# A change to a kernel

A Trainium2 kernel in raw Bass. Each change is traced through the code before it is run; then its result is given, and at the end why.

## The inputs

From the reference program:

~~~python
kernel_name = 'mk_seq_postln_d1_jaxref_r4_55e439'
~~~

The reference program's inputs, by name, type and shape:

~~~text
L0_attn_x: float32 [2, 2048, 256]
L0_attn_Wq: float32 [1024, 256]
L0_attn_Wk: float32 [1024, 256]
L0_attn_Wv: float32 [256, 256]
L0_attn_Wdl: float32 [192, 256]
L0_attn_Wdt: float32 [16, 256]
L0_attn_Wout: float32 [256, 256]
L0_attn_A_log: float32 [16]
L0_attn_dt_bias: float32 [16]
L0_attn_Lp: float32 [16, 12]
L0_attn_ln_g: float32 [256]
L0_attn_ln_b: float32 [256]
L0_ffn_wf: float32 [256, 256]
L0_ffn_uf: float32 [256, 256]
L0_ffn_bf: float32 [256]
L0_ffn_wi: float32 [256, 256]
L0_ffn_ui: float32 [256, 256]
L0_ffn_bi: float32 [256]
L0_ffn_wc: float32 [256, 256]
L0_ffn_uc: float32 [256, 256]
L0_ffn_bc: float32 [256]
L0_ffn_wo: float32 [256, 256]
L0_ffn_uo: float32 [256, 256]
L0_ffn_bo: float32 [256]
L0_ffn_in_c: float32 [256]
~~~

## The kernel

This version passes the check below. Parts that the changes do not touch are left out, as marked.

~~~python
import numpy as np
import concourse.bass as bass
from concourse import mybir
from contextlib import ExitStack
P = 128
F32 = mybir.dt.float32
F32R = mybir.dt.float32r
ALU = mybir.AluOpType
ACT = mybir.ActivationFunctionType
AX = mybir.AxisListType
H = 16
LV = 12
NL = LV + 1
NT = 4096
NC = NT // P
CB = 16
NSG = NC // 2
NG = 4 * NC
NEG = -1.0e30
LN2_64 = 64.0 * float(np.log(2.0))
# ... lines 21 to 39 stand in the diff
        n = s + 13 - d
# ... lines 41 to 49 left out
    sg, j = (s + 9) // 8, (s + 9) % 8
    return [(sg, j)] if 1 <= sg < NSG else []
def chunk_at(s, d):
    return (s - d) // 4 if s >= d and (s - d) % 4 == 0 and (s - d) // 4 < NC else None
# ... lines 54 to 58 left out
        ci, cc = s // 4, (s // 4) % CB
# ... lines 60 to 65 left out
    for sg, j in token_jobs(s):
        if j == 3:
            out += [("cgt", sg, 0)]
    for sg, j in token_jobs(s):
# ... lines 70 to 72 left out
MISC = {}
for _s in STEPS:
    for _job in misc_jobs(_s):
        MISC[_job] = (len(MISC) % 2, len(MISC) // 2)
INTER = {ci: n for n, ci in enumerate([c for c in range(NC) if c % CB])}
STATE = {ci: n for n, ci in enumerate([c for c in range(NC) if c % CB < CB - 1])}
# ... lines 79 to 93 left out
YUSE = {u: n for n, u in enumerate([u for u in UNITS if u[0] == "t" or (u[0] == "o" and u[1] < 16)])}
# ... lines 95 to 101 left out
def program(nc, x, xT, wqk, wtok, wout, wffn, cst, bcv, fv, out):
    ctx = ExitStack()
    with ctx:
        def sb(name, shape, dt=F32):
            return ctx.enter_context(nc.sbuf_tensor(name, shape, dt))
# ... lines 107 to 124 stand in the diff
        lr1 = sb("lr1", [P, 1])
        rs1 = sb("rs1", [P, 1])
# ... lines 127 to 136 left out
        def sb1(name, shape, dt=F32):
            return first.enter_context(nc.sbuf_tensor(name, shape, dt))
        xH, xL = [[sb1(f"{n}{i}", [P, 2, 256], F32R) for i in range(2)] for n in ("xH", "xL")]
# ... lines 140 to 165 stand in the diff
        zr = [sb1(f"zr{i}", [P, 256]) for i in range(2)]
# ... lines 167 to 169 left out
        c1 = [sb(f"c1{i}", [P, 2, 512]) for i in range(2)]
# ... lines 171 to 174 left out
        ident = cs[:, C_ID:C_ID + 128]
# ... lines 176 to 178 left out
        w0 = [t[:, :, :].rearrange("p m t -> p (m t)") for t in (QT[1], KT[1])]
        def kt(ap):
# ... lines 181 to 192 stand in the diff
        a_wh, a_xh, a_ea, a_qk = sem("a_wh"), sem("a_xh"), sem("a_ea"), sem("a_qk")
        a_u, a_l1, a_lw, a_ln = sem("a_u"), sem("a_l1"), sem("a_lw"), sem("a_ln")
        a_dv, a_dec, a_coef = sem("a_dv"), sem("a_dec"), sem("a_coef")
        a_e, a_sd, a_yt = sem("a_e"), sem("a_sd"), sem("a_yt")
# ... lines 197 to 208 stand in the diff
        def wcol(n, mt=None):
            return slice(256 * n + 128 * mt, 256 * n + 128 * mt + 128) if mt is not None else slice(256 * n, 256 * n + 256)
        block = ctx.enter_context(nc.Block())
        @block.sync
        def _(e):
            def load_xt(sg):
# ... lines 215 to 222 stand in the diff
                    e.dma_start(w0[k][:, c], kt(wqk)[:, k, c]).then_inc(l_wq[i], 16)
            load_xt(1)
            for sg in range(NSG):
                e.dma_start(xs[:, 2 * sg:2 * sg + 2, :], xv[:, 2 * sg:2 * sg + 2, :]).then_inc(l_x[sg], 16)
# ... lines 227 to 247 left out
        def _(e):
            def mm(o, a, b, start=True, stop=True):
                return e.matmul(o, a, b, start=start, stop=stop)
            def tr(o, i):
                return e.transpose(o, i, ident)
            def mm3(o, aH, aL, bH, bL, start, stop):
# ... lines 254 to 301 stand in the diff
                c, b = ci % 2, (ci // 2) % 2
                for n in range(2):
                    m, u = MISC["keys", ci, n]
                    if u:
                        e.wait_ge(m_free[m], u)
                    for q in range(4):
                        t = tr(MB[m][:, 128 * q:128 * q + 128], KT[b][:, 4 * n + q, 128 * c:128 * c + 128])
                    t.then_inc(p_kt, 1)
            def inter(ci):
                cc, c, b = ci % CB, ci % 2, (ci // 2) % 2
                nb = cc.bit_length()
                e.wait_ge(a_sd, 2 * (STATE[ci - 1] + 1))
                for e2 in range(2):
                    m, u = MISC["inter", ci, e2]
                    e.wait_ge(m_free[m], u)
                    for p in range(4):
                        t = mm(MB[m][:, 128 * p:128 * p + 32 * nb], QT[b][:, 4 * e2 + p, 128 * c:128 * c + 128],
                               Sd[:, 4 * e2 + p, :, 0:16 * nb])
                    t.then_inc(p_in, 1)
            def state(ci):
                sg, c, b = ci // 2, ci % 2, (ci // 2) % 2
                m, u = MISC["state", ci, 0]
                e.wait_ge(m_free[m], u)
                km, ku = MISC["keys", ci, 0]
                e.wait_ge(m_free[km], ku + 1)
                km, ku = MISC["keys", ci, 1]
                e.wait_ge(m_free[km], ku + 1)
                e.wait_ge(d_vw, sg + 1)
                for p in range(8):
                    t = mm(MB[m][:, 32 * p:32 * p + 32], Kt[:, 128 * p:128 * p + 128], Vw[b][:, c, 32 * p:32 * p + 32])
                t.then_inc(p_st, 1)
            def out_proj(ci):
# ... lines 334 to 351 stand in the diff
                for c in range(2):
                    m, u = MISC["tok", sg, c]
# ... lines 354 to 359 left out
            def project(sg, j):
# ... lines 361 to 372 left out
                for i in range(2):
                    c = slice(128 * (m0 + i), 128 * (m0 + i) + 128)
                    for k in range(2):
                        t = mm3(Q[:, 256 * i:256 * i + 256], wH[:, k, c], wL[:, k, c], xH[b][:, k, :], xL[b][:, k, :],
# ... lines 377 to 384 stand in the diff
                    for k in range(2):
                        t = mm3(B, c0H[:, k, :], c0L[:, k, :], wH[:, k, c], wL[:, k, c], k == 0, k == 1)
                t.then_inc(p_b0, 1)
            def turn_block(blk, t):
                e.wait_ge(d_x2, 16 * t + 4 * blk + 4)
                for k in range(2):
# ... lines 391 to 401 stand in the diff
                    y.then_inc(p_turn, 1)
# ... lines 403 to 423 left out
            def outputs(n):
# ... lines 425 to 446 left out
                                wH[:, k, wcol(WO)], wL[:, k, wcol(WO)], k == 0, k == 1)
# ... lines 448 to 469 stand in the diff
                for sg, j in project_jobs(s):
# ... lines 471 to 484 left out
        def _(e):
            def act(o, i, f, **kw):
                return e.activation(o, i, f, **kw)
# ... lines 488 to 498 left out
            def project(sg, j):
# ... lines 500 to 506 left out
                if sg == 1 and j == 0:
# ... lines 508 to 514 stand in the diff
                    act(KT[b][:, m0 - 8:m0 - 6, :], src, ACT.Copy).then_inc(a_qk, 1)
            def tokens(sg, j):
                b = sg % 2
                if j == 0:
                    for c in range(2):
                        m, u = MISC["tok", sg, c]
                        e.wait_ge(d_pre, 2 * sg + c + 1)
# ... lines 522 to 530 stand in the diff
                    e.wait_ge(a_u, sg + 1)
                    act(t3[:, :, :], t2[:, :, :], ACT.Ln, bias=1.0).then_inc(a_l1, 1)
# ... lines 533 to 537 left out
                if j == 4:
                    e.wait_ge(d_ll, sg + 1)
                    if sg >= 2:
                        m, u = MISC["state", max(c for c in STATE if c < 2 * sg - 2), 0]
                        e.wait_ge(m_free[m], u + 1)
                        e.wait_ge(d_zr, INTER[2 * sg - 3] + 1)
                    if sg >= 1:
                        e.wait_ge(d_vw, sg)
# ... lines 546 to 567 stand in the diff
                    e.wait_ge(p_kt, 2 * ci + n + 1)
                    if ci - 1 in STATE and n == 0:
                        e.wait_ge(p_st, STATE[ci - 1] + 1)
                    act(Kt[:, 512 * n:512 * n + 512], MB[m][:, :], ACT.Copy).then_inc(m_free[m], 1)
            def state(ci):
                nx = (ci % CB + 1).bit_length()
                if ci in MERGE:
                    e.wait_ge(d_S, MERGE[ci] + 1)
                else:
                    m, u = MISC["state", ci, 0]
                    e.wait_ge(m_free[m], u + 1)
                if ci == 0:
                    e.wait_ge(g_sd0, 1)
                if ci in INTER:
                    e.wait_ge(p_in, 2 * INTER[ci] + 2)
                for e2 in range(2):
                    r = slice(64 * e2, 64 * e2 + 64)
# ... lines 585 to 596 stand in the diff
                    e.wait_ge(p_proj, 8 * NSG)
                act(wH[:, :, wcol(n)], xt[n % 3][:, :, :], ACT.Copy).then_inc(a_wf, 1)
# ... lines 599 to 637 left out
            e.wait_ge(l_wt, 16)
            act(wtH[:, :, :], wt0, ACT.Copy).then_inc(a_wh, 1)
            split_x(0)
# ... lines 641 to 648 stand in the diff
                    split_wq(2 * (s + 15))
# ... lines 650 to 658 left out
                if 0 <= s < NG and s % 4 == 0:
# ... lines 660 to 666 stand in the diff
                for u in units_at(s):
# ... lines 668 to 674 left out
        def _(e):
            made = 0
            def tt(o, a, b, op):
                return e.tensor_tensor(o, a, b, op)
            def stt(o, a, s, b, op0, op1):
                return e.scalar_tensor_tensor(out=o, in0=a, scalar=s, in1=b, op0=op0, op1=op1)
            def split_x(sg):
                e.wait_ge(a_xh, sg + 1)
                if sg >= 2:
# ... lines 684 to 696 stand in the diff
                nb = cc.bit_length()
                n = 8 * nb * 16
# ... lines 699 to 718 left out
                for e2 in range(2):
                    m, u = MISC["inter", ci, e2]
# ... lines 721 to 728 stand in the diff
                cc, sg, c, b = ci % CB, ci // 2, ci % 2, (ci // 2) % 2
                nb, z = cc.bit_length(), ((cc + 1) & -(cc + 1)).bit_length() - 1
# ... lines 731 to 760 left out
            def out_proj(ci):
                nonlocal made
# ... lines 763 to 769 stand in the diff
                e.wait_ge(d_own, made)
                e.bn_aggr(mv1[:, :], st1[:, :]).then_inc(d_mv1, 1)
            def normalise(ci):
                nonlocal made
# ... lines 774 to 783 stand in the diff
                e.bn_stats(st2[:, :], x1[:, :]).then_inc(d_own, 1)
                made += 1
                e.wait_ge(d_own, made)
                e.bn_aggr(mv2[:, :], st2[:, :]).then_inc(d_mv2, 1)
# ... lines 788 to 790 left out
            def tokens(sg, j):
# ... lines 792 to 798 left out
                if j == 1:
# ... lines 800 to 803 left out
                    stt(t1[:, :, :], pre[:, :, :], -1.0, pre[:, :, :], ALU.mult, ALU.max).then_inc(d_abs, 1)
                if j == 2:
                    e.wait_ge(a_u, sg + 1)
# ... lines 807 to 817 stand in the diff
                    made += 1
                if j == 8:
                    e.wait_ge(d_own, made)
                    stt(t3[:, :, :], pre[:, :, :], 0.0, t3[:, :, :], ALU.max, ALU.add).then_inc(d_own, 1)
                    made += 1
                    sp4 = t3[:, :, :].rearrange("p c (h l) -> p c h l", l=NL)
# ... lines 824 to 830 stand in the diff
                if j == 3:
                    m, u = MISC["cgt", sg, 0]
# ... lines 833 to 860 stand in the diff
                        m, u = MISC["tok", sg, c]
                        e.wait_ge(m_free[m], u + 1)
# ... lines 863 to 891 stand in the diff
                tt(d1, banks[1][:, 0:256].rearrange("p (n t) -> p n t", t=128), bc(ident, 1, 2), ALU.mult).then_inc(d_own, 1)
# ... lines 893 to 950 left out
            def out_norm(n):
# ... lines 952 to 957 left out
                e.tensor_scalar(xs[:, n, :], xs[:, n, :], mv3[:, n, 0:1], rs3[:, n:n + 1], ALU.subtract,
                                ALU.mult).then_inc(d_out, 1)
            e.wait_ge(a_wh, 1)
            tt(wtL[:, :, :], wt0, wtH[:, :, :], ALU.subtract).then_inc(d_wl, 1)
# ... lines 962 to 969 stand in the diff
                    i = 2 * (s + 15)
                    c = slice(512 * i, 512 * i + 512)
# ... lines 972 to 988 left out
                if 0 <= s < NG and s % 4 == 1 and s // 4 in INTER:
# ... lines 990 to 1040 stand in the diff
                tt(lr, var, cs[:, C_EPS:C_EPS + 1].broadcast_to([P, n]), ALU.add).then_inc(g_own, 1)
                made += 1
                e.wait_ge(g_own, made)
                tt(rs, lr, cs[:, C_HALF:C_HALF + 1].broadcast_to([P, n]), ALU.pow).then_inc(done, 1)
            def gates(blk, t, mt):
# ... lines 1046 to 1051 left out
                elif blk < 3:
# ... lines 1053 to 1055 left out
                    tt(c2L[y][:, mt, :], gb[mt][1][:, :], c2H[y][:, mt, :], ALU.subtract).then_inc(g_c2l, 1)
            def outputs(n):
                e.wait_ge(a_hh, n + 1)
# ... lines 1059 to 1064 stand in the diff
            for s in STEPS:
# ... lines 1066 to 1078 left out
                for u in units_at(s):
                    if u[0] == "g":
                        gates(*u[1:])
                    elif u[0] == "o":
                        if u[1] < 16:
                            outputs(u[1])
                        if 0 <= u[1] - 1 < 16:
# ... lines 1086 to 1105 stand in the diff
    c = np.zeros((P, C_END), np.float32)
# ... lines 1107 to 1110 left out
    def level(a, b):
# ... lines 1112 to 1130 stand in the diff
def kernel(**a):
# ... lines 1132 to 1140 left out
    fv = np.concatenate([np.stack([f["f_bf"], f["f_bi"], f["f_bc"]], 1).reshape(2, P, 3).transpose(1, 0, 2).reshape(P, 6),
                         f["f_in_c"].reshape(2, P).T], 1)
    data = {
        "x": x,
# ... lines 1145 to 1151 stand in the diff
        "fv": fv,
# ... lines 1153 to 1160 left out
~~~

## The check

Each version is built for the chip and then run in the instruction-level simulator with its race detector on. The run must end, and the outputs must be finite and agree with the reference within bounds. A version can fail by a data race, a semaphore race, a deadlock, NaN or inf, wrong values, a read of memory that it has not written, or a refusal by the build. The simulator fills memory that was never written with NaN and refuses most reads of bytes that still belong to an earlier tile. The race detector takes semaphore waits and drains, with what follows from them, as order. Queue order serves between TensorE's matmuls and transposes, except in the row-tile case below; on another engine it does not order a compute instruction's write after an earlier compute instruction's read, whatever the distance. It also counts as data races, when nothing orders them, two engines on one PSUM bank and 32-partition quadrant, reads included; two matmuls from different row tiles of one tiling mode into one bank and quadrant; and two Pool instructions in which different Q7 cores both read or both write the same 16 partitions, the cores being counted from each operand's start partition. A wait on an engine's compute instruction covers its earlier compute instructions. Most reads of SBUF or PSUM bytes last written under another tensor's name are refused, padding included.

## Change 1, to the kernel above

~~~diff
--- before.py
+++ after.py
@@ -21,19 +21,17 @@
 TINY = 2.0 ** -64
 EPS = 1e-5
 C_TRI, C_ONE, C_ID = 0, 128, 256
-C_MC, C_MF, C_NC, C_NF, C_OWN, C_EPS = 384, 408, 488, 496, 512, 520
-C_HALF, C_END = 521, 522
+C_M8, C_EPS, C_HALF, C_AT, C_CT = 384, 416, 417, 418, 930
+C_END = 1442
 B_LP, B_BI, B_AL, B_G, B_B, B_BO = 0, 208, 416, 432, 688, 944
 B_END = 1200
 WF, WI, WC, UF, UI, UC, WO, UO = range(8)
-def heads_of(g):
-    return [8 * (g // 2) + (g % 2) + 2 * i for i in range(4)]
 def bc(ap, axis, n):
     shape = list(ap.shape)
     shape.insert(axis, n)
     return ap.unsqueeze(axis).broadcast_to(shape)
 STEPS = range(-17, NG + 13)
-FIRST_FFN = NG + 2
+FIRST_FFN = NG + 3
 def token_jobs(s):
     out = []
     for d, j in ((11, 7), (0, 0), (0, 1), (1, 2), (3, 8), (4, 3), (5, 4), (6, 5)):
@@ -107,18 +105,17 @@
         def sem(name):
             return ctx.enter_context(nc.semaphore(name))
         banks = [ctx.enter_context(nc.psum_tensor(f"bank{i}", [P, 512], F32)) for i in range(8)]
-        PB, XB, YB, MB = banks[1:3], banks[3], banks[4:6], banks[6:8]
+        XP, YB, MB = banks[1:5], banks[5], banks[6:8]
         xs = sb("xs", [P, NC, 256])
         wH, wL = [sb(n, [P, 2, 2048], F32R) for n in ("wH", "wL")]
         wtH, wtL = [sb(n, [P, 2, 464], F32R) for n in ("wtH", "wtL")]
         xt = [sb(f"xt{i}", [P, 2, 256]) for i in range(3)]
         wo = sb("wo", [P, 2, 256])
-        cs = sb("cs", [P, C_END])
+        cs = sb("cs", [P, C_CT])
         bv = sb("bv", [P, B_END])
         fvs = sb("fvs", [P, 8])
         yt = sb("yt", [P, 256])
         oo = sb("oo", [P, 256])
-        nn = sb("nn", [P, 256])
         x1 = sb("x1", [P, 256])
         st1 = sb("st1", [P, 6])
         mv1 = sb("mv1", [P, 2])
@@ -140,26 +137,24 @@
         QT = [sb1(f"QT{i}", [P, 8, 256]) for i in range(2)]
         KT = [sb1(f"KT{i}", [P, 8, 256]) for i in range(2)]
         Kt = sb1("Kt", [P, 1024])
-        V = [sb1(f"V{i}", [P, 2, 528]) for i in range(3)]
+        V = [sb1(f"V{i}", [P, 2, 384]) for i in range(3)]
         Vw = [sb1(f"Vw{i}", [P, 2, 256]) for i in range(2)]
         pre = sb1("pre", [P, 2, 208])
-        t1, t2, t3, t4, t5 = [sb1(f"t{i}", [P, 2, 208]) for i in range(1, 6)]
+        t1, t2, t3, t4 = [sb1(f"t{i}", [P, 2, 208]) for i in range(1, 5)]
         ll = sb1("ll", [P, 2, 208])
         eA = sb1("eA", [P, H])
-        gg = sb1("gg", [P, 2, H])
-        cgt = sb1("cgt", [P, 2, 2 * H])
-        ncg = [sb1(f"ncg{i}", [P, 2, H]) for i in range(2)]
+        ng = sb1("ng", [P, 2, 4, 32])
+        cgt = sb1("cgt", [P, 320])
         dcol = sb1("dcol", [P, 2, H])
         dv = sb1("dv", [P, 2, H])
         dec = [sb1(f"dec{i}", [P, 2, 8]) for i in range(2)]
         coef = [sb1(f"coef{i}", [P, 2, H, 4]) for i in range(2)]
-        lfp = sb1("lfp", [P, 1280])
-        lcp = sb1("lcp", [P, 384])
-        Lf = [sb1(f"Lf{i}", [P, H, 16]) for i in range(4)]
-        Lc = [sb1(f"Lc{i}", [P, H, 8]) for i in range(4)]
-        X = [sb1(f"X{i}", [P, 512]) for i in range(3)]
-        E = [sb1(f"E{i}", [P, 512]) for i in range(2)]
-        W = [sb1(f"W{i}", [P, 512]) for i in range(2)]
+        prod = sb1("prod", [P, H, 8, 4])
+        C = sb1("C", [P, 2, H, 32])
+        CT = [sb1(f"CT{i}", [P, 512]) for i in range(2)]
+        AT = [sb1(f"AT{i}", [P, 4, 128]) for i in range(2)]
+        E = sb1("E", [P, H, 128])
+        W = sb1("W", [P, H, 128])
         S = sb1("S", [P, 8, 4, 16])
         Sd = sb1("Sd", [P, 8, 2, 64])
         zt = sb1("zt", [P, 1024])
@@ -181,12 +176,12 @@
             return ap.rearrange("(k p) n -> p k n", p=P)
         xv = x.rearrange("(n p) d -> p n d", p=P)
         ov = out.rearrange("(t n p) d -> p t n d", t=2, p=P)
-        l_wt, l_cst, l_wo, l_out = sem("l_wt"), sem("l_cst"), sem("l_wo"), sem("l_out")
+        l_wt, l_cst, l_wo, l_out, l_c = sem("l_wt"), sem("l_cst"), sem("l_wo"), sem("l_out"), sem("l_c")
         l_wq = [sem(f"l_wq{i}") for i in range(4)]
         l_xt = [sem(f"l_xt{i}") for i in range(3)]
         l_x = [sem(f"l_x{i}") for i in range(NSG)]
         p_tok, p_proj, p_cg = sem("p_tok"), sem("p_proj"), sem("p_cg")
-        p_sc, p_xt, p_y, p_kt = sem("p_sc"), sem("p_xt"), sem("p_y"), sem("p_kt")
+        p_sc, p_x, p_y, p_kt = sem("p_sc"), sem("p_x"), sem("p_y"), sem("p_kt")
         p_in, p_st, p_yt, p_op = sem("p_in"), sem("p_st"), sem("p_yt"), sem("p_op")
         g_v0 = sem("g_v0")
         p_b0, p_turn, p_gate, p_o = sem("p_b0"), sem("p_turn"), sem("p_gate"), sem("p_o")
@@ -197,12 +192,13 @@
         a_wf, a_c0, a_yh, a_g = sem("a_wf"), sem("a_c0"), sem("a_yh"), sem("a_g")
         a_c1, a_c2, a_hh = sem("a_c1"), sem("a_c2"), sem("a_hh")
         d_own, d_wl, d_xl, d_pre, d_abs = sem("d_own"), sem("d_wl"), sem("d_xl"), sem("d_pre"), sem("d_abs")
-        d_gg, d_tm, d_ll, d_vw, d_L = sem("d_gg"), sem("d_tm"), sem("d_ll"), sem("d_vw"), sem("d_L")
+        d_gg, d_tm, d_ll, d_vw = sem("d_gg"), sem("d_tm"), sem("d_ll"), sem("d_vw")
+        d_red, d_ct = sem("d_red"), sem("d_ct")
         d_w, d_zr, d_S = sem("d_w"), sem("d_zr"), sem("d_S")
         d_oo, d_mv1, d_nn, d_mv2, d_x2 = [sem(n) for n in ("d_oo", "d_mv1", "d_nn", "d_mv2", "d_x2")]
         d_b0, d_y, d_c1, d_c2 = sem("d_b0"), [sem("d_y0"), sem("d_y1")], sem("d_c1"), sem("d_c2")
         d_c2l, d_mv3, d_out = sem("d_c2l"), sem("d_mv3"), sem("d_out")
-        g_own, g_wl, g_sd0, g_x, g_prod = sem("g_own"), sem("g_wl"), sem("g_sd0"), sem("g_x"), sem("g_prod")
+        g_own, g_wl, g_sd0, g_at, g_prod, g_ng = [sem(n) for n in ("g_own", "g_wl", "g_sd0", "g_at", "g_prod", "g_ng")]
         g_rs1, g_x1, g_rs2 = sem("g_rs1"), sem("g_x1"), sem("g_rs2")
         g_wf, g_c0, g_c1l, g_c2l, g_hh, g_rs3 = [sem(n) for n in ("g_wf", "g_c0", "g_c1l", "g_c2l", "g_hh", "g_rs3")]
         m_free = [sem("m_free0"), sem("m_free1")]
@@ -215,8 +211,10 @@
                 e.dma_start(xt[sg % 3][:, :, :], kt(xT)[:, :, 256 * sg:256 * sg + 256]).then_inc(l_xt[sg % 3], 16)
             e.dma_start(wt0, kt(wtok)).then_inc(l_wt, 16)
             load_xt(0)
-            for o, i in ((cs, cst), (bv, bcv), (fvs, fv)):
+            for o, i in ((cs, cst[:, 0:C_CT]), (bv, bcv), (fvs, fv)):
                 e.dma_start(o[:, :], i).then_inc(l_cst, 16)
+            for c in range(2):
+                e.dma_start(C[:, c, :, :].rearrange("p h l -> p (h l)"), cst[:, C_CT:C_END]).then_inc(l_c, 16)
             for i in (0, 2, 1, 3):
                 for k in range(2):
                     c = slice(512 * i, 512 * i + 512)
@@ -254,48 +252,51 @@
                 mm(o, aH, bH, start, False)
                 mm(o, aH, bL, False, False)
                 return mm(o, aL, bH, False, stop)
-            def scores(G):
-                ci, g, i = G // 4, G % 4, G % 2
+            def exponents(ci):
+                b = ci % 2
+                e.wait_ge(d_ct, ci + 1)
+                e.wait_ge(g_at, ci + 1)
+                if ci:
+                    e.wait_ge(d_w, 4 * ci)
+                for j in range(4):
+                    for q in range(4):
+                        r = slice(32 * q, 32 * q + 32)
+                        m = e.matmul(XP[q][:, :].rearrange("p (h t) -> p h t", h=H)[:, :, 8 * j:8 * j + 8], AT[b][r, j, :],
+                                     CT[b][r, :].rearrange("p (h t) -> p h t", h=H)[:, :, 8 * j:8 * j + 8],
+                                     start=True, stop=True, tile_position=(32 * q, 0))
+                m.then_inc(p_x, 1)
+            def scores(ci, u):
                 sg, c, b = ci // 2, ci % 2, (ci // 2) % 2
-                hs = heads_of(g)
-                r = 64 * (hs[0] % 2)
-                if G >= 2:
-                    e.wait_ge(d_w, G - 1)
-                if c == 0 and g == 0:
+                e.wait_ge(a_e, 4 * ci + 2 * u + 2)
+                if c == 0 and u == 0:
                     e.wait_ge(a_qk, 8 * sg + 8)
-                for n, h in enumerate(hs):
-                    m = mm(PB[i][:, 128 * n:128 * n + 128], KT[b][r:r + 64, h // 2, 128 * c:128 * c + 128],
-                           QT[b][r:r + 64, h // 2, 128 * c:128 * c + 128])
+                for n in range(8):
+                    r, j, q = 64 * (n % 2), n // 2, 4 * u + n // 2
+                    m = mm(XP[2 * u + n % 2][:, 128 * j:128 * j + 128], KT[b][r:r + 64, q, 128 * c:128 * c + 128],
+                           QT[b][r:r + 64, q, 128 * c:128 * c + 128])
                 m.then_inc(p_sc, 1)
-            def turn_x(G):
-                e.wait_ge(g_x, G + 1)
-                if G:
-                    e.wait_ge(a_e, G)
-                for n in range(4):
-                    m = tr(XB[:, 128 * n:128 * n + 128], X[G % 3][:, 128 * n:128 * n + 128])
-                m.then_inc(p_xt, 1)
-            def weigh(G):
-                ci, g, i = G // 4, G % 4, G % 2
+            def weigh(ci, u):
                 sg, c = ci // 2, ci % 2
-                e.wait_ge(d_w, G + 1)
-                if g == 0:
-                    m, u = MISC["tok", sg, c]
-                    e.wait_ge(m_free[m], u + 1)
-                    if ci >= 2:
-                        e.wait_ge(d_oo, ci - 1)
+                e.wait_ge(d_w, 4 * ci + 2 * u + 2)
+                if u == 0:
+                    m, n = MISC["tok", sg, c]
+                    e.wait_ge(m_free[m], n + 1)
+                    if ci:
+                        e.wait_ge(d_oo, ci)
                     if ci == 0:
                         e.wait_ge(g_v0, 3)
-                k, odd = g // 2, g % 2
-                for n, h in enumerate(heads_of(g)):
-                    v = 32 * h if odd else 32 * h + 16
-                    y = e.matmul(YB[ci % 2][32 * n:32 * n + 32, 128 * k:128 * k + 128], V[sg % 3][:, c, v:v + 32],
-                                 W[i][:, 128 * n:128 * n + 128], start=not odd, stop=bool(odd) and ci % CB == 0,
-                                 tile_position=(0, 32 * n), skip_group_check=True)
+                for o in range(2):
+                    for n in range(4):
+                        h = 8 * u + 4 * o + n
+                        v = 192 * u + 48 * n + 16 * o
+                        y = e.matmul(YB[32 * n:32 * n + 32, 128 * u:128 * u + 128], V[sg % 3][:, c, v:v + 32],
+                                     W[:, h, :], start=u == 0 and o == 0, stop=False,
+                                     tile_position=(0, 32 * n), skip_group_check=True)
                 y.then_inc(p_y, 1)
             def add_inter(ci):
                 e.wait_ge(d_zr, INTER[ci] + 1)
                 for k in range(2):
-                    y = e.matmul(YB[ci % 2][:, 128 * k:128 * k + 128], zr[ci % 2][:, 128 * k:128 * k + 128], ident,
+                    y = e.matmul(YB[:, 128 * k:128 * k + 128], zr[ci % 2][:, 128 * k:128 * k + 128], ident,
                                  start=False, stop=True, skip_group_check=True)
                 y.then_inc(p_yt, 1)
             def keys(ci):
@@ -334,18 +335,20 @@
                 e.wait_ge(a_yt, ci + 1)
                 if ci == 0:
                     e.wait_ge(l_wo, 16)
-                if ci == NC - 1:
-                    e.wait_ge(d_y[1], 2)
                 for k in range(2):
-                    t = mm(YB[ci % 2][:, 256:512], yt[:, 128 * k:128 * k + 128], wo[:, k, :], k == 0, k == 1)
+                    t = mm(YB[:, 256:512], yt[:, 128 * k:128 * k + 128], wo[:, k, :], k == 0, k == 1)
                 t.then_inc(p_op, 1)
             def decays(sg):
                 m, u = MISC["cgt", sg, 0]
                 e.wait_ge(d_gg, sg + 1)
                 e.wait_ge(m_free[m], u)
-                g2 = gg[:, :, :].rearrange("p c h -> p (c h)")
+                g2 = ng[:, :, 0, 0:H]
                 mm(MB[m][:, 0:32], cs[:, C_TRI:C_TRI + 128], g2)
-                mm(MB[m][:, 32:64], cs[:, C_ONE:C_ONE + 128], g2).then_inc(p_cg, 1)
+                mm(MB[m][:, 32:64], cs[:, C_ONE:C_ONE + 128], g2)
+                for c in range(2):
+                    t = mm(MB[m][:, 64 + 128 * c:192 + 128 * c], ng[:, c, :, :].rearrange("p q h -> p (q h)"),
+                           cs[:, C_TRI:C_TRI + 128])
+                t.then_inc(p_cg, 1)
             def tokens(sg):
                 b = sg % 2
                 e.wait_ge(d_xl, sg + 1)
@@ -377,8 +380,7 @@
                                 k == 0, k == 1)
                 t.then_inc(p_proj, 1)
             def first_bias():
-                e.wait_ge(d_w, NG)
-                e.wait_ge(a_e, NG)
+                e.wait_ge(d_w, 4 * NC)
                 e.wait_ge(g_wf, 8)
                 e.wait_ge(g_c0, 1)
                 for B, c in ((banks[0][:, :], slice(256 * UF, 256 * UF + 512)), (banks[1][:, 0:256], wcol(UC))):
@@ -391,11 +393,7 @@
                     use = YUSE["t", blk, t]
                     if use:
                         e.wait_ge(d_y[k], use)
-                    elif k == 0:
-                        e.wait_ge(d_oo, NC - 1)
-                    else:
-                        e.wait_ge(a_yt, NC)
-                    if use == 2 and k == 1:
+                    elif k == 1:
                         e.wait_ge(d_oo, NC)
                     for q in range(4):
                         y = tr(banks[4 + k][:, 128 * q:128 * q + 128], xs[:, 16 * t + 4 * blk + q, 128 * k:128 * k + 128])
@@ -448,22 +446,28 @@
                 m.then_inc(p_o, 1)
             e.wait_ge(l_cst, 48)
             for s in STEPS:
-                if 0 <= s < NG:
-                    scores(s)
-                if 0 <= s - 2 < NG:
-                    weigh(s - 2)
-                if 0 <= s < NG and s % 4 == 0:
-                    keys(s // 4)
-                if 0 <= s < NG and s % 4 == 1 and (s // 4) % CB:
-                    inter(s // 4)
-                if 0 <= s < NG and s % 4 == 2 and (s // 4) % CB < CB - 1:
-                    state(s // 4)
-                if (ci := chunk_at(s, 5)) is not None and ci in INTER:
-                    add_inter(ci)
-                if (ci := chunk_at(s, 7)) is not None:
-                    out_proj(ci)
-                if 0 <= s < NG:
-                    turn_x(s)
+                ci, n = s // 4, s % 4
+                if 0 <= ci < NC and n == 0:
+                    exponents(ci)
+                if (c1 := chunk_at(s, 4)) is not None:
+                    weigh(c1, 1)
+                    if c1 in INTER:
+                        add_inter(c1)
+                if 0 <= ci < NC:
+                    if n == 0:
+                        keys(ci)
+                    if n == 1:
+                        scores(ci, 0)
+                        if ci in INTER:
+                            inter(ci)
+                    if n == 2:
+                        scores(ci, 1)
+                        if ci in STATE:
+                            state(ci)
+                    if n == 3:
+                        weigh(ci, 0)
+                if (c1 := chunk_at(s, 6)) is not None:
+                    out_proj(c1)
                 for sg, j in token_jobs(s):
                     if j == 3:
                         decays(sg)
@@ -508,7 +512,7 @@
                     e.wait_ge(d_wl, 5)
                     e.wait_ge(g_wl, 4)
                 if sg >= 2 and j == 0:
-                    e.wait_ge(p_sc, 8 * (sg - 2) + 8)
+                    e.wait_ge(p_sc, 4 * (sg - 2) + 4)
                 if q:
                     act(QT[b][:, m0:m0 + 2, :], src, ACT.Copy, scale=0.125).then_inc(a_qk, 1)
                 else:
@@ -522,9 +526,11 @@
                         if sg < 3 and c == 0:
                             e.wait_ge(g_v0, sg + 1)
                         if sg >= 3 and c == 0:
-                            e.wait_ge(p_y, 8 * (sg - 3) + 8)
-                        act(V[sg % 3][:, c, 16:528].rearrange("p (h d) -> p h d", d=32)[:, :, 0:16],
-                            MB[m][:, 0:256].rearrange("p (h d) -> p h d", d=16), ACT.Copy).then_inc(m_free[m], 1)
+                            e.wait_ge(p_y, 4 * (sg - 3) + 4)
+                        for u in range(2):
+                            v = act(V[sg % 3][:, c, 192 * u:192 * u + 192].rearrange("p (n o d) -> p o n d", n=4, o=3)[:, 0:3:2],
+                                    MB[m][:, 128 * u:128 * u + 128].rearrange("p (o n d) -> p o n d", o=2, n=4), ACT.Copy)
+                        v.then_inc(m_free[m], 1)
                 if j == 1:
                     e.wait_ge(d_abs, sg + 1)
                     act(t2[:, :, :], t1[:, :, :], ACT.Exp, scale=-1.0).then_inc(a_u, 1)
@@ -546,22 +552,16 @@
                     act(dv[:, :, :], dcol[:, :, :], ACT.Exp).then_inc(a_dv, 1)
                     for e2 in range(2):
                         r = slice(64 * e2, 64 * e2 + 64)
-                        act(dec[b][r, :, :], cgt[r, 1, :].rearrange("p (c q e) -> p c q e", c=2, e=2)[:, :, :, e2],
-                            ACT.Exp).then_inc(a_dec, 1)
+                        act(dec[b][r, :, :], cgt[r, 32:64].rearrange("p (c q e) -> p c q e", c=2, e=2)[:, :, :, e2],
+                            ACT.Exp, scale=-1.0).then_inc(a_dec, 1)
                     act(coef[b][:, :, :, :].rearrange("p c h b -> p (c h) b"),
                         ll[:, :, :].rearrange("p c (h l) -> p (c h) l", l=NL)[:, :, 8:12], ACT.Exp).then_inc(a_coef, 1)
-            def exps(G):
-                ci, g, i = G // 4, G % 4, G % 2
-                sg, c, b = ci // 2, ci % 2, (ci // 2) % 2
-                e.wait_ge(p_xt, G + 1)
-                if g == 0 and c == 0:
-                    e.wait_ge(d_ll, sg + 1)
-                if G >= 2:
-                    e.wait_ge(d_w, G - 1)
-                for n, h in enumerate(heads_of(g)):
-                    x = act(E[i][:, 128 * n:128 * n + 128], XB[:, 128 * n:128 * n + 128], ACT.Exp,
-                            bias=ncg[b][:, c, h:h + 1])
-                x.then_inc(a_e, 1)
+            def exps(ci):
+                e.wait_ge(p_x, ci + 1)
+                if ci:
+                    e.wait_ge(d_w, 4 * ci)
+                for q in range(4):
+                    act(E[:, :, 32 * q:32 * q + 32], XP[q][:, :].rearrange("p (h t) -> p h t", h=H), ACT.Exp).then_inc(a_e, 1)
             def keys(ci):
                 for n in range(2):
                     m, u = MISC["keys", ci, n]
@@ -585,12 +585,12 @@
                     act(Sd[r, :, e2, 0:16 * nx], S[r, :, 0:nx, :].rearrange("p q b d -> p q (b d)"),
                         ACT.Copy).then_inc(a_sd, 1)
             def turn_y(ci):
-                e.wait_ge(p_y, 4 * ci + 4)
+                e.wait_ge(p_y, 2 * ci + 2)
                 if ci in INTER:
                     e.wait_ge(p_yt, INTER[ci] + 1)
                 if ci:
                     e.wait_ge(p_op, ci)
-                act(yt[:, :], YB[ci % 2][:, 0:256], ACT.Copy).then_inc(a_yt, 1)
+                act(yt[:, :], YB[:, 0:256], ACT.Copy).then_inc(a_yt, 1)
             def split_ffn(n):
                 e.wait_ge(l_xt[n % 3], wf_landed(n))
                 if n == 0:
@@ -641,8 +641,8 @@
             e.wait_ge(l_cst, 48)
             act(eA[:, :], bv[:, B_AL:B_AL + H], ACT.Exp).then_inc(a_ea, 1)
             for s in STEPS:
-                if 0 <= s < NG:
-                    exps(s)
+                if 0 <= s < NG and s % 4 == 0:
+                    exps(s // 4)
                 if (sg := split_x_at(s)) is not None:
                     split_x(sg)
                 if s in (-15, -14):
@@ -660,7 +660,7 @@
                     keys(s // 4)
                 if 0 <= s < NG and s % 4 == 2 and s // 4 in STATE:
                     state(s // 4)
-                if (ci := chunk_at(s, 6)) is not None:
+                if (ci := chunk_at(s, 5)) is not None:
                     turn_y(ci)
                 for sg, j in token_jobs(s):
                     tokens(sg, j)
@@ -684,13 +684,15 @@
                     e.wait_ge(p_proj, 8 * (sg - 2) + 8)
                 i = sg % 2
                 tt(xL[i][:, :, :], xt[sg % 3][:, :, :], xH[i][:, :, :], ALU.subtract).then_inc(d_xl, 1)
-            def weights(G):
-                i = G % 2
-                e.wait_ge(p_sc, G + 1)
-                e.wait_ge(a_e, G + 1)
-                if G >= 2:
-                    e.wait_ge(p_y, G - 1)
-                tt(W[i][:, :], PB[i][:, :], E[i][:, :], ALU.mult).then_inc(d_w, 1)
+            def weights(ci, u):
+                e.wait_ge(p_sc, 2 * ci + u + 1)
+                e.wait_ge(a_e, 4 * ci + 4)
+                if ci:
+                    e.wait_ge(p_y, 2 * ci + u - 1)
+                for o in range(2):
+                    hs = slice(8 * u + o, 8 * u + 8, 2)
+                    tt(W[:, hs, :], XP[2 * u + o][:, :].rearrange("p (h t) -> p h t", h=4), E[:, hs, :],
+                       ALU.mult).then_inc(d_w, 1)
             def inter(ci):
                 nonlocal made
                 cc, sg, c, b = ci % CB, ci // 2, ci % 2, (ci // 2) % 2
@@ -721,8 +723,8 @@
                     e.wait_ge(m_free[m], u + 1)
                 if ci - 2 in INTER:
                     e.wait_ge(p_yt, INTER[ci - 2] + 1)
-                e.tensor_reduce(zr[ci % 2][:, :].rearrange("p (h d) -> p h d", d=16),
-                                zt[:, 0:16 * nb * 16].rearrange("p (h b d) -> p h d b", h=H, d=16), AX.X,
+                e.tensor_reduce(zr[ci % 2][:, :].rearrange("p (k n o d) -> p k o n d", k=2, n=4, o=2),
+                                zt[:, 0:16 * nb * 16].rearrange("p (k o n b d) -> p k o n d b", k=2, o=2, n=4, d=16), AX.X,
                                 ALU.add).then_inc(d_zr, 1)
             def state(ci):
                 nonlocal made
@@ -763,7 +765,7 @@
                 e.wait_ge(p_op, ci + 1)
                 if ci % 2 == 0:
                     e.wait_ge(l_x[ci // 2], 16)
-                tt(oo[:, :], YB[ci % 2][:, 256:512], xs[:, ci, :], ALU.add).then_inc(d_oo, 1)
+                tt(oo[:, :], YB[:, 256:512], xs[:, ci, :], ALU.add).then_inc(d_oo, 1)
                 e.wait_ge(d_oo, ci + 1)
                 e.bn_stats(st1[:, :], oo[:, :]).then_inc(d_own, 1)
                 made += 1
@@ -774,10 +776,10 @@
                 e.wait_ge(g_rs1, ci + 1)
                 if ci:
                     e.wait_ge(g_x1, ci)
-                stt(nn[:, :], oo[:, :], mv1[:, 0:1], bv[:, B_G:B_G + 256], ALU.subtract, ALU.mult).then_inc(d_own, 1)
+                stt(oo[:, :], oo[:, :], mv1[:, 0:1], bv[:, B_G:B_G + 256], ALU.subtract, ALU.mult).then_inc(d_own, 1)
                 made += 1
                 e.wait_ge(d_own, made)
-                stt(nn[:, :], nn[:, :], rs1[:, 0:1], bv[:, B_B:B_B + 256], ALU.mult, ALU.add).then_inc(d_nn, 1)
+                stt(oo[:, :], oo[:, :], rs1[:, 0:1], bv[:, B_B:B_B + 256], ALU.mult, ALU.add).then_inc(d_nn, 1)
             def outer_stats(ci):
                 nonlocal made
                 e.wait_ge(g_x1, ci + 1)
@@ -807,11 +809,11 @@
                     e.tensor_scalar(t1[:, :, :], t2[:, :, :], 1.0, None, ALU.add).then_inc(d_own, 1)
                     made += 1
                     e.wait_ge(d_own, made)
-                    stt(t5[:, :, :], t1[:, :, :], -1.0, t2[:, :, :], ALU.add, ALU.subtract).then_inc(d_own, 1)
+                    stt(t1[:, :, :], t1[:, :, :], -1.0, t2[:, :, :], ALU.add, ALU.subtract).then_inc(d_own, 1)
                     made += 1
                     e.wait_ge(d_own, made)
                     e.wait_ge(a_lw, sg + 1)
-                    tt(t4[:, :, :], t4[:, :, :], t5[:, :, :], ALU.mult).then_inc(d_own, 1)
+                    tt(t4[:, :, :], t4[:, :, :], t1[:, :, :], ALU.mult).then_inc(d_own, 1)
                     made += 1
                     e.wait_ge(d_own, made)
                     tt(t3[:, :, :], t3[:, :, :], t4[:, :, :], ALU.subtract).then_inc(d_own, 1)
@@ -824,7 +826,9 @@
                     e.wait_ge(d_own, made)
                     if sg == 0:
                         e.wait_ge(a_ea, 1)
-                    stt(gg[:, :, :], sp4[:, :, :, LV], -1.0, bc(eA[:, :], 1, 2), ALU.mult, ALU.mult).then_inc(d_gg, 1)
+                        e.wait_ge(g_ng, 1)
+                    tt(ng[:, :, :, 0:H], bc(sp4[:, :, :, LV], 2, 4), eA[:, :].unsqueeze(1).unsqueeze(1).broadcast_to([P, 2, 4, H]),
+                       ALU.mult).then_inc(d_gg, 1)
                     e.tensor_scalar(t1[:, :, :], t3[:, :, :], TINY, None, ALU.max).then_inc(d_tm, 1)
                     e.tensor_scalar(t4[:, :, :], pre[:, :, :], LN2_64, 0.0, ALU.add, ALU.min).then_inc(d_own, 1)
                     made += 1
@@ -833,28 +837,29 @@
                     e.wait_ge(p_cg, sg + 1)
                     if sg:
                         e.wait_ge(a_dec, 2 * sg)
-                    e.tensor_copy(cgt[:, :, :].rearrange("p a n -> p (a n)"), MB[m][:, 0:64]).then_inc(m_free[m], 1)
+                        e.wait_ge(g_at, 2 * sg)
+                    e.tensor_copy(cgt[:, :], MB[m][:, 0:320]).then_inc(m_free[m], 1)
                 if j == 4:
                     m, u = MISC["cgt", sg, 0]
-                    cg = cgt[:, 0, :].rearrange("p (c h) -> p c h", c=2)
-                    tot = cgt[:, 1, :].rearrange("p (c h) -> p c h", c=2)
+                    cg = cgt[:, 0:32].rearrange("p (c h) -> p c h", c=2)
+                    tot = cgt[:, 32:64].rearrange("p (c h) -> p c h", c=2)
                     e.wait_ge(m_free[m], u + 1)
                     e.wait_ge(a_ln, sg + 1)
                     if sg >= 1:
                         e.wait_ge(g_prod, 2 * sg)
                         e.wait_ge(a_coef, sg)
-                    if sg >= 2:
-                        e.wait_ge(a_e, 8 * (sg - 2) + 8)
-                    e.tensor_scalar(ncg[b][:, :, :], cg, -1.0, None, ALU.mult).then_inc(d_own, 1)
-                    tt(dcol[:, :, :], tot, cg, ALU.subtract).then_inc(d_own, 1)
-                    made += 2
+                        e.wait_ge(d_ct, 2 * sg)
+                    tt(dcol[:, :, :], cg, tot, ALU.subtract).then_inc(d_own, 1)
+                    made += 1
+                    tt(t2[:, :, :], t2[:, :, :], t4[:, :, :], ALU.add).then_inc(d_own, 1)
+                    made += 1
                     e.wait_ge(d_own, made)
-                    tt(t2[:, :, :], t2[:, :, :], t4[:, :, :], ALU.add).then_inc(d_own, 1)
-                    made += 1
-                    e.wait_ge(d_own, made)
-                    tt(ll[:, :, :].rearrange("p c (h l) -> p (c h) l", l=NL),
-                       t2[:, :, :].rearrange("p c (h l) -> p (c h) l", l=NL), bc(cgt[:, 0, :], 2, NL),
-                       ALU.add).then_inc(d_ll, 1)
+                    t2v = t2[:, :, :].rearrange("p c (h l) -> p (c h) l", l=NL)
+                    tt(C[:, :, :, 24:28].rearrange("p c h l -> p (c h) l"), t2v[:, :, 4:8], bc(cgt[:, 0:32], 2, 4),
+                       ALU.subtract).then_inc(d_own, 1)
+                    made += 1
+                    tt(ll[:, :, :].rearrange("p c (h l) -> p (c h) l", l=NL), t2v, bc(cgt[:, 0:32], 2, NL),
+                       ALU.subtract).then_inc(d_ll, 1)
                 if j == 5:
                     e.wait_ge(a_dv, sg + 1)
                     for c in range(2):
@@ -863,29 +868,27 @@
                     if sg >= 2:
                         e.wait_ge(p_st, STATE[max(c for c in STATE if c < 2 * sg - 2)] + 1)
                     for c in range(2):
-                        w = tt(Vw[b][:, c, :].rearrange("p (h d) -> p h d", d=16),
-                               V[sg % 3][:, c, 16:528].rearrange("p (h d) -> p h d", d=32)[:, :, 0:16],
-                               bc(dv[:, c, :], 2, 16), ALU.mult)
+                        for u in range(2):
+                            w = tt(Vw[b][:, c, 128 * u:128 * u + 128].rearrange("p (o n d) -> p o n d", o=2, n=4),
+                                   V[sg % 3][:, c, 192 * u:192 * u + 192].rearrange("p (n o d) -> p o n d", n=4, o=3)[:, 0:3:2],
+                                   bc(dv[:, c, 8 * u:8 * u + 8].rearrange("p (o n) -> p o n", o=2), 3, 16), ALU.mult)
                     w.then_inc(d_vw, 1)
-            def reduce_levels(ci):
+            def turn_levels(ci):
                 nonlocal made
-                n = ci % 4
+                c = ci % 2
                 e.wait_ge(g_prod, ci + 1)
-                if ci >= 4:
-                    e.wait_ge(g_x, 4 * (ci - 4) + 4)
-                e.tensor_reduce(Lf[n][:, :, :], lfp[:, :].rearrange("p (h s l) -> p h s l", h=H, s=16), AX.X,
-                                ALU.add).then_inc(d_own, 1)
-                e.tensor_reduce(Lc[n][:, :, :], lcp[:, :].rearrange("p (h s l) -> p h s l", h=H, s=8), AX.X,
-                                ALU.add).then_inc(d_own, 1)
-                made += 2
+                if ci < 2:
+                    e.wait_ge(l_c, 32)
+                e.tensor_reduce(C[:, c, :, 16:24], prod[:, :, :, :], AX.X, ALU.max).then_inc(d_red, 1)
+                e.wait_ge(d_red, ci + 1)
+                if ci >= 2:
+                    e.wait_ge(p_x, ci - 1)
                 e.wait_ge(d_own, made)
-                tt(Lf[n][:, :, :], Lf[n][:, :, :], bc(cs[:, C_NF:C_NF + 16], 1, H), ALU.add).then_inc(d_L, 1)
-                tt(Lc[n][:, :, :], Lc[n][:, :, :], bc(cs[:, C_NC:C_NC + 8], 1, H), ALU.add).then_inc(d_L, 1)
+                e.transpose(CT[c][:, :], C[:, c, :, :].rearrange("p h l -> p (h l)")).then_inc(d_ct, 1)
             def first_bias():
                 nonlocal made
-                e.wait_ge(p_y, NG)
-                e.wait_ge(a_e, NG)
-                e.wait_ge(g_x, NG)
+                e.wait_ge(p_y, 2 * NC)
+                e.wait_ge(p_x, NC)
                 e.wait_ge(p_b0, 1)
                 d0, d1 = [t[:, :].rearrange("p (n t) -> p n t", t=128) for t in (hh[0], cu[0])]
                 tt(d0, banks[0][:, :].rearrange("p (n t) -> p n t", t=128), bc(ident, 1, 4), ALU.mult).then_inc(d_own, 1)
@@ -962,8 +965,10 @@
             split_x(0)
             e.wait_ge(l_cst, 48)
             for s in STEPS:
-                if 0 <= s - 1 < NG:
-                    weights(s - 1)
+                if 0 <= s < NG and s % 4 in (1, 2):
+                    weights(s // 4, s % 4 - 1)
+                if (ci := chunk_at(s, 6)) is not None:
+                    out_proj(ci)
                 if (sg := split_x_at(s)) is not None:
                     split_x(sg)
                 if s in (-15, -14):
@@ -990,51 +995,37 @@
                     inter(s // 4)
                 if 0 <= s < NG and s % 4 == 2 and s // 4 in STATE:
                     state(s // 4)
-                if (ci := chunk_at(s, 8)) is not None:
-                    out_proj(ci)
                 for sg, j in token_jobs(s):
                     tokens(sg, j)
-                if (ci := chunk_at(s, 9)) is not None:
+                if (ci := chunk_at(s, 7)) is not None:
                     normalise(ci)
+                if (ci := chunk_at(s, 8)) is not None:
+                    outer_stats(ci)
                 if (ci := chunk_at(s, 10)) is not None:
-                    outer_stats(ci)
-                if (ci := chunk_at(s, 12)) is not None:
                     outer_norm(ci)
                 for sg, j in token_jobs(s):
                     if j in (5, 7):
-                        reduce_levels(2 * sg + (j - 5) // 2)
+                        turn_levels(2 * sg + (j - 5) // 2)
         @block.gpsimd
         def _(e):
             made = 0
             def tt(o, a, b, op):
                 return e.tensor_tensor(o, a, b, op)
-            def exponents(G):
-                nonlocal made
-                ci, g, i = G // 4, G % 4, G % 3
-                h0 = heads_of(g)[0]
-                x4 = X[i][:, :].rearrange("p (h b s) -> p h b s", h=4, b=8)
-                if g == 0:
-                    e.wait_ge(d_L, 2 * ci + 2)
-                if G >= 3:
-                    e.wait_ge(p_xt, G - 2)
-                tt(x4, bc(Lf[ci % 4][:, h0:h0 + 7:2, :], 2, 8),
-                   cs[:, C_OWN:C_OWN + 8].unsqueeze(1).unsqueeze(3).broadcast_to([P, 4, 8, 16]), ALU.mult).then_inc(g_own, 1)
-                made += 1
-                e.wait_ge(g_own, made)
-                tt(x4, x4, bc(Lc[ci % 4][:, h0:h0 + 7:2, :], 3, 16), ALU.add).then_inc(g_x, 1)
-            def products(sg, c):
-                nonlocal made
+            def levels(sg, c):
+                ci = 2 * sg + c
+                if ci >= 2:
+                    e.wait_ge(p_x, ci - 1)
+                m, u = MISC["cgt", sg, 0]
+                e.wait_ge(m_free[m], u + 1)
+                tt(AT[c][:, :, :], cs[:, C_AT:C_AT + 512].rearrange("p (j s) -> p j s", j=4),
+                   bc(cgt[:, 64 + 128 * c:192 + 128 * c], 1, 4), ALU.add).then_inc(g_at, 1)
                 l3 = ll[:, c, :].rearrange("p (h l) -> p h l", l=NL)
                 if c == 0:
                     e.wait_ge(d_ll, sg + 1)
-                if 2 * sg + c:
-                    e.wait_ge(d_L, 2 * (2 * sg + c))
-                tt(lfp[:, :].rearrange("p (h s l) -> p h s l", h=H, s=16), bc(l3[:, :, 0:5], 2, 16),
-                   bc(cs[:, C_MF:C_MF + 80].rearrange("p (s l) -> p s l", l=5), 1, H), ALU.mult).then_inc(g_own, 1)
-                made += 1
-                e.wait_ge(g_own, made)
-                tt(lcp[:, :].rearrange("p (h s l) -> p h s l", h=H, s=8), bc(l3[:, :, 5:8], 2, 8),
-                   bc(cs[:, C_MC:C_MC + 24].rearrange("p (s l) -> p s l", l=3), 1, H), ALU.mult).then_inc(g_prod, 1)
+                if ci:
+                    e.wait_ge(d_red, ci)
+                tt(prod[:, :, :, :], bc(l3[:, :, 0:4], 2, 8),
+                   bc(cs[:, C_M8:C_M8 + 32].rearrange("p (s l) -> p s l", l=4), 1, H), ALU.add).then_inc(g_prod, 1)
             def root(rs, lr, var, done):
                 nonlocal made
                 n = list(var.shape)[1]
@@ -1059,6 +1050,7 @@
                 dst = xs[:, n:n + 17:16, :]
                 tt(dst, dst, hh[n % 2][:, :].rearrange("p (t n) -> p t n", t=2), ALU.add).then_inc(g_hh, 1)
             e.memset(Sd[:, :, :, :], 0.0).then_inc(g_sd0, 1)
+            e.memset(ng[:, :, :, :], 0.0).then_inc(g_ng, 1)
             for v in V:
                 e.memset(v[:, :, :], 0.0).then_inc(g_v0, 1)
             e.wait_ge(l_cst, 48)
@@ -1086,20 +1078,18 @@
                             n = u[1] - 1
                             e.wait_ge(d_mv3, 2 * n + 2)
                             root(rs3[:, n:n + 17:16], lr3[:, n:n + 17:16], mv3[:, n:n + 17:16, 1], g_rs3)
-                if 0 <= s + 2 < NG:
-                    exponents(s + 2)
-                if (ci := chunk_at(s, 8)) is not None:
+                if (ci := chunk_at(s, 6)) is not None:
                     e.wait_ge(d_mv1, ci + 1)
                     root(rs1[:, :], lr1[:, :], mv1[:, 1:2], g_rs1)
                 for sg, j in token_jobs(s):
                     if j in (5, 7):
-                        products(sg, (j - 5) // 2)
-                if (ci := chunk_at(s, 9)) is not None:
+                        levels(sg, (j - 5) // 2)
+                if (ci := chunk_at(s, 7)) is not None:
                     e.wait_ge(d_nn, ci + 1)
                     if ci % 2 == 0:
                         e.wait_ge(l_x[ci // 2], 16)
-                    tt(x1[:, :], nn[:, :], xs[:, ci, :], ALU.add).then_inc(g_x1, 1)
-                if (ci := chunk_at(s, 10)) is not None:
+                    tt(x1[:, :], oo[:, :], xs[:, ci, :], ALU.add).then_inc(g_x1, 1)
+                if (ci := chunk_at(s, 8)) is not None:
                     e.wait_ge(d_mv2, ci + 1)
                     root(rs2[:, :], lr2[:, :], mv2[:, 1:2], g_rs2)
 def constants():
@@ -1112,19 +1102,24 @@
         v = a ^ b
         return int(v).bit_length()
     for p in range(P):
-        for b in range(8):
-            k = p // 16
-            if b < k:
-                c[p, C_MC + 3 * b + level(k, b) - 1] = 1.0
-            if b > k:
-                c[p, C_NC + b] = NEG
-            if b == k:
-                c[p, C_OWN + b] = 1.0
-        for s in range(16):
-            if s <= p % 16:
-                c[p, C_MF + 5 * s + level(p % 16, s)] = 1.0
-            else:
-                c[p, C_NF + s] = NEG
+        for s in range(8):
+            for l in range(4):
+                c[p, C_M8 + 4 * s + l] = 0.0 if s <= p % 8 and level(p % 8, s) == l else NEG
+    a = np.zeros((4, 32, 4, 16, 8), np.float32)
+    for q in range(4):
+        for j in range(4):
+            k = 4 * q + j
+            a[q, 16:24, j, k, :] = np.eye(8)
+            for b in range(16):
+                if b < k:
+                    a[q, 23 + level(k, b), j, b, :] = 1.0
+                if b > k:
+                    a[q, 28, j, b, :] = NEG
+    c[:, C_AT:C_AT + 512] = a.reshape(P, 512)
+    r = np.zeros((H, 32), np.float32)
+    r[:, 0:16] = np.eye(H)
+    r[:, 28] = 1.0
+    c[:, C_CT:C_CT + 512] = r.reshape(-1)
     c[:, C_EPS] = EPS
     c[:, C_HALF] = -0.5
     return c
@@ -1145,7 +1140,7 @@
         "xT": x.T,
         "wqk": np.concatenate([f["Wq"], f["Wk"]], 0).T,
         "wtok": np.concatenate([f["Wv"], dlt], 0).T,
-        "wout": f["Wout"].T,
+        "wout": f["Wout"].T.reshape(2, 2, 4, 16, 256).transpose(0, 2, 1, 3, 4).reshape(256, 256),
         "wffn": np.stack([f["f_" + n].T for n in ("wf", "wi", "wc", "uf", "ui", "uc", "wo", "uo")], 1),
         "cst": constants(),
         "bcv": np.broadcast_to(row, (P, B_END)),
~~~

### Trace

1. The hunks in order.
- Constants: the `C_M8/C_EPS/C_HALF/C_AT/C_CT` layout with `C_END` 1442, `FIRST_FFN` at NG+3, `heads_of` gone.
- PSUM: `XP` = banks 1-4, one `YB` = bank 5, `MB` = banks 6-7. `cs` is [P,930] and `nn` is gone.
- SBUF: V slots of 384, `ng`, `cgt` [P,320], `prod`, `C`, `CT`, `AT`, whole-chunk `E` and `W`.
- Semaphores: `l_c`, `p_x`, `d_red`, `d_ct`, `g_at`, `g_ng` are new; `d_L`, `g_x`, `p_xt` are gone.
- Sync: two DMAs fill `C[:, c]`, each adding 16 to `l_c`.
- PE: `exponents` per chunk, `scores`/`weigh` per half, wider `decays`, new step order.
- ACT: V copy, `dec` scale, `exps`, `turn_y` at distance 5.
- DVE: `weights`, `zr` order, in-place `oo`, tokens j 2/8/3/4/5, `turn_levels`, `first_bias`.
- Pool: `levels`, the `ng` memset, x1 from `oo`.
- Host: tables and the `wout` permutation.

2. Space. Floats removed: nn 256, V 864, t5 416, gg 32, cgt 64, ncg 64, lfp 1280, lcp 384, Lf 1024, Lc 512, X 1536, E 1024, W 1024, cs 522, in all 9002. Floats added: ng 256, cgt 320, prod 512, C, CT and AT 1024 each, E and W 2048 each, cs 930, in all 9186. The growth is 736 bytes per partition, too small to pursue without the total.

3. Does the exponent algebra hold? In `CT[32q+l, h, t]`, rows 0-15 are the identity over heads, 16-23 the fine levels, 24-27 levels 4-7 minus cg, and 28 is one. `AT` rows 0-15 hold the cumulative gate at s, rows 16-23 an identity in block k=4q+j, row `23+level(k,b)` a one for b<k, row 28 NEG for b>k. For k=5, b=4 the block level is 1, so row 24 is picked, which holds t2 level 4; 3+1=4 agrees. `ng` is now positive, and `ll = t2 - cg`, `dcol = cg - tot` and `scale=-1.0` on `dec` flip together. The `prod` mask is additive with `ALU.max`, so one unmasked level survives. The values close.

4. Are the row tiles of `exponents` safe? Tile q writes only `XP[q]`, with `tile_position=(32 * q, 0)`. Scores of partitions 0-63 go to `XP[2u]` and of 64-127 to `XP[2u+1]`. Before chunk ci, `e.wait_ge(d_w, 4 * ci)` orders all reads of the banks, and through `p_sc` the earlier score matmuls. Scores u=0 waits `a_e` 4ci+2, so banks 1-2 are read out; u=1 waits 4ci+4. Each `start=True` clears bits and not data, as the Trainium skill's PSUM page states, so the four strided j pieces survive. Closed.

5. W and V. Score n is head 8u+n at `XP[2u+n%2]`, column block n//2; `slice(8 * u + o, 8 * u + 8, 2)` gives the same four heads. `weigh` takes head 8u+4o+n with V at 192u+48n+16o: o=0 reads [head, zero] and o=1 reads [zero, head]. The ACT copy fills slots 0 and 2, and the Pool memset supplies the middle slot. `zr` and `wout` use the same (k,n,o,d) order. W reuse waits `p_y` 2ci+u-1; for ci=1, u=0 that is 1, the first half of chunk 0. Closed.

6. YB in one bank. Weigh(0,0) runs at s=3, weigh(0,1) at 4, out_proj(0) at 6 after `a_yt`, weigh(1,0) at 7 after `d_oo` 1. The start in out_proj clears bits only after ACT has read columns 0:256. The next first start, at u=0, o=0 for each n, clears each quadrant again, so u=1, o=0 overwrites. Closed.

7. `C`, writers and order. Sync issues, with no wait in front:
`e.dma_start(C[:, c, :, :].rearrange("p h l -> p (h l)"), cst[:, C_CT:C_END]).then_inc(l_c, 16)`
This writes all 32 columns of every head, 24:28 included, with zeros there. Who else writes `C`? At j==4 DVE runs
`tt(C[:, :, :, 24:28]...t2v[:, :, 4:8]...)`,
and at `turn_levels` it reduces into 16:24. The only wait on the new semaphore is `if ci < 2: e.wait_ge(l_c, 32)`, inside `turn_levels`.

8. Which comes first for sg=0? `token_jobs` lists (5,4) and (6,5), with n = s+13-d. Job 4 falls at s=-8 and job 5, which calls `turn_levels(0)`, at s=-7. Job 4 therefore precedes the `l_c` wait in DVE program order. Its waits at sg=0 are `m_free[m]` for the cgt copy, `a_ln` 1 and `d_own`; `g_prod`, `a_coef` and `d_ct` apply only from sg=1.

9. Can another wait order the DMA before job 4? Those waits lead back to `l_cst` 48, `l_wt`, `l_xt` and `l_wq`, none of which the C DMAs increment. `l_cst` belongs to three transfers issued earlier. The `l_wq` transfers are issued later on the same queue, but the skill's DMA page says completion is not FIFO per issuing engine and that a later DMA's semaphore says nothing of an earlier one's other engines; only the full completion count orders. The wait at s=-7 protects the reduce and the transpose, not the write already made. So no wait on `l_c` orders the DMA write of `C[:, :, :, 24:28]` and the DVE write of the same bytes. Had the DMA landed late, levels 4-7 of chunks 0 and 1 would be zero.

10. Reuse of `C`, `CT` and `AT` later. Job 4 of sg≥1 waits `d_ct` 2sg, so both transposes have read `C`. `turn_levels` waits `p_x` ci-1 before rewriting `CT[c]`, and `levels` does the same for `AT[c]`. `cgt` is overwritten after `a_dec` 2sg and `g_at` 2sg. `prod` waits `d_red` ci. Closed.

11. Deadlock? turn_levels(2sg) runs at s=8sg-7 and needs exponents(2sg-2) of step 8sg-8; turn_levels(2sg+1) at 8sg-2 needs exponents(2sg-1) of 8sg-4. DVE weights(1,1) at s=6 needs scores(1,1), issued by PE at 6 before out_proj(0). No cycle appears.

12. In-place `oo`. The reload for ci+1 follows `outer_stats(ci)`, which waits `g_x1` ci+1, so the Pool read is finished. The second `stt` waits `d_own`. Closed.

13. Weighing. Values, banks and step order hold. One access is uncovered on every schedule by any wait on `l_c`: job 4 of sg=0 writes `C` one step before the only one. The remaining doubt is whether the detector gives transfers of one queue a completion order through the later `l_wq` waits, which the skill denies. The forecast is a data race between the constant load of `C` and that DVE write.

Verdict before the run: it fails with a data race (chance of passing: 17 in 100).

### Result

The version failed with a data race.

~~~text
RaceCondition: Single-core race (core 0)
READ(KT1) without proper synchronization with prior op WRITE(KT1) which is Activation instruction #611, but this READ is only synchronized with Activation instructions through #610.
Prior Instruction I-7517 : ACT Activation wait:S[p_proj]>=128 out=[dt.float32@KT1_set+1536:[[2048, 128], [1, 512]]] in=[dt.float32@bank0_set:[[512, 128], [1, 512]], 0, 1, 0] func=ActivationFunctionType.Copy  update:S[a_qk]++1
Current Instruction I-5171 :  PE Matmult out=[dt.float32@bank6_set+256:[[512, 128], [1, 128]]] in=[dt.float32@cs_set+256:[[930, 128], [1, 128]], dt.float32@KT1_set+1536:[[2048, 128], [1, 128]]] start_tensor_calc=True stop_tensor_calc=True is_transpose=True tile_size=(128, 128) tile_position=(0, 0) 
~~~

## Trying a fix

The PE transpose reads `KT1+1536`: in `keys`, that is n=1, q=2, c=0. ACT #611 writes rows 6:8 of the same tile in `project`; its `p_proj>=128` is 8*16, so the group is sg=15 and the chunk is ci=30. PE is ordered only through ACT #610. Before the change, `scores` of the first group ran ahead of `keys` and its `a_qk` wait for 8*sg+8 covered both. The new PE step order puts `exponents` and `keys` at n == 0 and `scores(ci, 0)` with that wait at n == 1, so `keys` of an even chunk reads without it; earlier groups are likely covered by other waits. The count is needed at the first reader, hence in `keys`. The same slip, a wait placed after the first access, stands in step 9 of the trace: job 4 of sg=0 writes `C` before the `l_c` wait. That is mended too.

~~~diff
--- before.py
+++ after.py
@@ -302,4 +302,6 @@
             def keys(ci):
                 c, b = ci % 2, (ci // 2) % 2
+                if c == 0:
+                    e.wait_ge(a_qk, 8 * (ci // 2) + 8)
                 for n in range(2):
                     m, u = MISC["keys", ci, n]
@@ -855,4 +857,6 @@
                     made += 1
                     e.wait_ge(d_own, made)
+                    if sg == 0:
+                        e.wait_ge(l_c, 32)
                     t2v = t2[:, :, :].rearrange("p c (h l) -> p (c h) l", l=NL)
                     tt(C[:, :, :, 24:28].rearrange("p c h l -> p (c h) l"), t2v[:, :, 4:8], bc(cgt[:, 0:32], 2, 4),
~~~

The `a_qk` count of 8*sg+8 includes ACT #611, and the odd chunk, `inter` and `scores` follow that wait in PE order. The last projection falls at step 8*sg-2, before `keys` at 8*sg, and `exponents` is issued ahead of `keys`, so ACT is not held and no cycle appears. The two loads of `C` are issued early and reach 32 without a condition. The doubt is a race hidden in the tail, where FFN tiles reuse memory and banks, or a value error. Chance of passing: 66 in 100.

The patched version passed the check.

The run confirms that the patched version passes; it was not run on a chip. The `a_qk` wait in `keys` cures the reported fault. It gives up no part of the change, and the wait left in `scores` is now redundant. No run reported the `C` pair, so the `l_c` hunk is likely added order. That earlier groups are covered by other waits was a guess at left-out lines.

## Why change 1 failed

The rule is the check's and the Trainium skill's: engines run in parallel, and only semaphores, with what follows from them, order one engine's read after another's write. Before the change these reads had no wait of their own; they inherited one from `scores`, issued earlier in the same PE step. Program order passes a wait on to later calls only. A chip could transpose stale keys, so it could be harmed too.

The trace in hindsight. The forecast of a data race was right, but by a cause that the run did not report: steps 7 to 9 blamed `C`, while the reported pair is KT1, which no step follows. Step 13 says "Values, banks and step order hold", yet `keys` moved ahead of the `a_qk` wait. It also says "One access is uncovered on every schedule" of the `C` write, and the access that the check did find uncovered went unnamed. Step 9 has a later DMA's semaphore say "nothing of an earlier one's other engines"; the skill's DMA page gives that for a later k = 1 transfer. The `C` and `wqk` transfers span 128 partitions, so k is likely 16 for both, and each strongly ordered increment lands after that engine's earlier writes. Whether DVE meets an `l_wq` wait before job 4 rests on left-out lines. The patched version adds an `l_c` wait there, so its pass does not settle whether the `C` pair was a race.

To carry over. When a change reorders calls on one engine, list for each moved call every buffer it reads and find the wait that covered it; a wait inside a call that used to run just before, as in `scores` before `keys`, is lost once that call comes later.
